# Expert phase: per-tile staging of the second bias in its own SBUF ring, with the semaphore counts and weight-prefetch waits reworked

A Trainium2 kernel in raw Bass, reviewed for correctness before it was run.

## The reference

~~~python
import numpy as np
import jax
import jax.numpy as jnp
def _softmax(x, axis=-1):
    return jax.nn.softmax(x, axis=axis)
def _gelu(x):
    return jax.nn.gelu(x, approximate=True)
def _silu(x):
    return jax.nn.silu(x)
def _sigmoid(x):
    return jax.nn.sigmoid(x)
def _layernorm(x, axis=-1, eps=1e-05):
    m = jnp.mean(x, axis=axis, keepdims=True)
    v = jnp.var(x, axis=axis, keepdims=True)
    return (x - m) / jnp.sqrt(v + eps)
def _scatter_add(tgt, idx, src, axis=0):
    return tgt.at[idx].add(src)
def _segment_sum(src, seg, n):
    return jax.ops.segment_sum(src, seg, n)
kernel_name = 'mk_gnn_resnorm_d2_gnn_r8_46cb7a'
def setup_inputs(seed: int=0):
    np.random.seed(seed)
    _w = jnp.asarray
    def _rec_inputs():
        import jax
        import jax.numpy as jnp
        _gk = jax.random.key(seed)
        x = -0.0003713 + 1 * jax.random.normal(jax.random.fold_in(_gk, 1), (6250, 256), jnp.float32)
        _s = jax.random.randint(jax.random.fold_in(_gk, 2), (50000,), 0, 6250, jnp.int32)
        _d = jax.random.randint(jax.random.fold_in(_gk, 3), (50000,), 0, 6250, jnp.int32)
        _loop = jnp.arange(6250, dtype=jnp.int32)
        src = jnp.concatenate([_s, _d, _loop])
        dst = jnp.concatenate([_d, _s, _loop])
        _o = jnp.argsort(dst, stable=True)
        src = src[_o]
        dst = dst[_o]
        return (x, src, dst)
    x, src, dst = _rec_inputs()
    def _L0_gnn_setup():
        import jax, jax.numpy as jnp
        import numpy as np
        N, M, E = (6250, 1250, 62500)
        IN_CH, OUT_CH, HEADS = (256, 32, 8)
        NEG_SLOPE = 0.2
        EPS = 1e-16
        key = jax.random.key(seed)
        k1, k2, k3, k4, k5, k6 = jax.random.split(key, 6)
        x = jax.random.normal(k1, (N, IN_CH), dtype=jnp.float32)
        node_idx = jax.random.randint(k2, (E,), 0, N, dtype=jnp.int32)
        edge_idx = jax.random.randint(k3, (E,), 0, M, dtype=jnp.int32)
        hyperedge_index = jnp.stack([node_idx, edge_idx], axis=0)
        hyperedge_attr = jax.random.normal(k4, (M, IN_CH), dtype=jnp.float32)
        W = jax.random.normal(k5, (IN_CH, HEADS * OUT_CH), dtype=jnp.float32) / np.sqrt(IN_CH)
        att = jax.random.normal(k6, (1, HEADS, 2 * OUT_CH), dtype=jnp.float32) / np.sqrt(2 * OUT_CH)
        return {'x': x, 'hyperedge_index': hyperedge_index, 'hyperedge_attr': hyperedge_attr, 'W': W, 'att': att}
    _L0_gnn_all = _L0_gnn_setup()
    _L0_gnn_in = {k: v for k, v in _L0_gnn_all.items() if k in ('hyperedge_attr', 'W', 'att')}
    del _L0_gnn_all
    def _L1_gnn_setup():
        import jax, jax.numpy as jnp
        import numpy as np
        N_NODES = 2048
        N_EDGES = 32768
        D_IN = 256
        D = 256
        H = 512
        E = 64
        TOP_K = 2
        CAP = 1024
        BN_EPS = 1e-05
        def _moe_ff(x, Wg, bg, w1, b1, w2, b2):
            N = x.shape[0]
            logits = x @ Wg + bg
            vals, idx = jax.lax.top_k(logits, TOP_K)
            gates = jax.nn.softmax(vals, axis=-1)
            e_flat = idx.reshape(-1)
            g_flat = gates.reshape(-1)
            tok = jnp.arange(N * TOP_K) // TOP_K
            order = jnp.argsort(e_flat)
            e_s, tok_s, g_s = (e_flat[order], tok[order], g_flat[order])
            counts = jnp.bincount(e_flat, length=E)
            offs = jnp.concatenate([jnp.zeros((1,), counts.dtype), jnp.cumsum(counts)[:-1]])
            rank = jnp.arange(N * TOP_K) - offs[e_s]
            valid = rank < CAP
            slot = jnp.where(valid, e_s * CAP + rank, E * CAP)
            buf = jnp.zeros((E * CAP + 1, D), x.dtype).at[slot].set(x[tok_s])
            h = buf[:E * CAP].reshape(E, CAP, D)
            h1 = jax.nn.gelu(jnp.einsum('ecd,edh->ech', h, w1) + b1[:, None, :], approximate=False)
            h2 = jnp.einsum('ech,ehd->ecd', h1, w2) + b2[:, None, :]
            out_buf = h2.reshape(E * CAP, D)
            y_s = jnp.where(valid[:, None], out_buf[jnp.minimum(slot, E * CAP - 1)], 0.0)
            return jnp.zeros((N, D), x.dtype).at[tok_s].add(g_s[:, None] * y_s)
        def _forward(feats, W_gc, b_gc, W_res, b_res, Wg, bg, w1, b1, w2, b2, gamma, beta, src, dst):
            n = feats.shape[0]
            ones = jnp.ones((src.shape[0],), feats.dtype)
            deg_out = jnp.clip(jax.ops.segment_sum(ones, src, num_segments=n), 1.0)
            deg_in = jnp.clip(jax.ops.segment_sum(ones, dst, num_segments=n), 1.0)
            h = feats * jax.lax.rsqrt(deg_out)[:, None]
            m = jax.ops.segment_sum(h[src], dst, num_segments=n) * jax.lax.rsqrt(deg_in)[:, None]
            gc = m @ W_gc + b_gc
            x = gc + (feats @ W_res + b_res)
            core = _moe_ff(x, Wg, bg, w1, b1, w2, b2)
            y = x + core
            mean = jnp.mean(y, axis=0)
            var = jnp.mean((y - mean) ** 2, axis=0)
            return (y - mean) * jax.lax.rsqrt(var + BN_EPS) * gamma + beta
        key = jax.random.key(seed)
        ks = jax.random.split(key, 16)
        s = lambda d: 1.0 / np.sqrt(d)
        inp = {'feats': jax.random.normal(ks[0], (N_NODES, D_IN), jnp.float32), 'W_gc': jax.random.normal(ks[1], (D_IN, D), jnp.float32) * s(D_IN), 'b_gc': jnp.zeros((D,), jnp.float32), 'W_res': jax.random.normal(ks[2], (D_IN, D), jnp.float32) * s(D_IN), 'b_res': jnp.zeros((D,), jnp.float32), 'Wg': jax.random.normal(ks[3], (D, E), jnp.float32) * s(D), 'bg': jnp.zeros((E,), jnp.float32), 'w1': jax.random.normal(ks[4], (E, D, H), jnp.float32) * s(D), 'b1': jnp.zeros((E, H), jnp.float32), 'w2': jax.random.normal(ks[5], (E, H, D), jnp.float32) * s(H), 'b2': jnp.zeros((E, D), jnp.float32), 'gamma': jnp.ones((D,), jnp.float32), 'beta': jnp.zeros((D,), jnp.float32), 'src': jax.random.randint(ks[6], (N_EDGES,), 0, N_NODES), 'dst': jax.random.randint(ks[7], (N_EDGES,), 0, N_NODES)}
        return inp
    _L1_gnn_all = _L1_gnn_setup()
    _L1_gnn_in = {k: v for k, v in _L1_gnn_all.items() if k in ('W_gc', 'b_gc', 'W_res', 'b_res', 'Wg', 'bg', 'w1', 'b1', 'w2', 'b2', 'gamma', 'beta')}
    del _L1_gnn_all
    return {'x': x, 'src': src, 'dst': dst, 'L0_gnn_hyperedge_attr': _L0_gnn_in['hyperedge_attr'], 'L0_gnn_W': _L0_gnn_in['W'], 'L0_gnn_att': _L0_gnn_in['att'], 'L1_gnn_W_gc': _L1_gnn_in['W_gc'], 'L1_gnn_b_gc': _L1_gnn_in['b_gc'], 'L1_gnn_W_res': _L1_gnn_in['W_res'], 'L1_gnn_b_res': _L1_gnn_in['b_res'], 'L1_gnn_Wg': _L1_gnn_in['Wg'], 'L1_gnn_bg': _L1_gnn_in['bg'], 'L1_gnn_w1': _L1_gnn_in['w1'], 'L1_gnn_b1': _L1_gnn_in['b1'], 'L1_gnn_w2': _L1_gnn_in['w2'], 'L1_gnn_b2': _L1_gnn_in['b2'], 'L1_gnn_gamma': _L1_gnn_in['gamma'], 'L1_gnn_beta': _L1_gnn_in['beta']}
def reference(x, src, dst, L0_gnn_hyperedge_attr, L0_gnn_W, L0_gnn_att, L1_gnn_W_gc, L1_gnn_b_gc, L1_gnn_W_res, L1_gnn_b_res, L1_gnn_Wg, L1_gnn_bg, L1_gnn_w1, L1_gnn_b1, L1_gnn_w2, L1_gnn_b2, L1_gnn_gamma, L1_gnn_beta):
    import jax
    import jax.numpy as jnp
    def _L0_gnn_ref(x, hyperedge_index, hyperedge_attr, W, att):
        import jax, jax.numpy as jnp
        import numpy as np
        N, M, E = (6250, 1250, 62500)
        IN_CH, OUT_CH, HEADS = (256, 32, 8)
        NEG_SLOPE = 0.2
        EPS = 1e-16
        node = hyperedge_index[0]
        edge = hyperedge_index[1]
        num_nodes = x.shape[0]
        num_edges = hyperedge_attr.shape[0]
        xh = (x @ W).reshape(num_nodes, HEADS, OUT_CH)
        eh = (hyperedge_attr @ W).reshape(num_edges, HEADS, OUT_CH)
        x_i = xh[node]
        x_j = eh[edge]
        alpha = jnp.sum(jnp.concatenate([x_i, x_j], axis=-1) * att, axis=-1)
        alpha = jax.nn.leaky_relu(alpha, NEG_SLOPE)
        amax = jax.ops.segment_max(alpha, node, num_segments=num_nodes)
        alpha = jnp.exp(alpha - amax[node])
        asum = jax.ops.segment_sum(alpha, node, num_segments=num_nodes)
        alpha = alpha / (asum[node] + EPS)
        ones = jnp.ones((node.shape[0],), dtype=x.dtype)
        D = jax.ops.segment_sum(ones, node, num_segments=num_nodes)
        Dinv = jnp.where(D > 0, 1.0 / D, 0.0)
        B = jax.ops.segment_sum(ones, edge, num_segments=num_edges)
        Binv = jnp.where(B > 0, 1.0 / B, 0.0)
        msg1 = Binv[edge][:, None, None] * alpha[:, :, None] * x_i
        out_e = jax.ops.segment_sum(msg1, edge, num_segments=num_edges)
        msg2 = Dinv[node][:, None, None] * alpha[:, :, None] * out_e[edge]
        out_n = jax.ops.segment_sum(msg2, node, num_segments=num_nodes)
        return out_n.reshape(num_nodes, HEADS * OUT_CH)
    def _L1_gnn_ref(feats, W_gc, b_gc, W_res, b_res, Wg, bg, w1, b1, w2, b2, gamma, beta, src, dst):
        import jax, jax.numpy as jnp
        import numpy as np
        N_NODES = 2048
        N_EDGES = 32768
        D_IN = 256
        D = 256
        H = 512
        E = 64
        TOP_K = 2
        CAP = 1024
        BN_EPS = 1e-05
        def _moe_ff(x, Wg, bg, w1, b1, w2, b2):
            N = x.shape[0]
            logits = x @ Wg + bg
            vals, idx = jax.lax.top_k(logits, TOP_K)
            gates = jax.nn.softmax(vals, axis=-1)
            e_flat = idx.reshape(-1)
            g_flat = gates.reshape(-1)
            tok = jnp.arange(N * TOP_K) // TOP_K
            order = jnp.argsort(e_flat)
            e_s, tok_s, g_s = (e_flat[order], tok[order], g_flat[order])
            counts = jnp.bincount(e_flat, length=E)
            offs = jnp.concatenate([jnp.zeros((1,), counts.dtype), jnp.cumsum(counts)[:-1]])
            rank = jnp.arange(N * TOP_K) - offs[e_s]
            valid = rank < CAP
            slot = jnp.where(valid, e_s * CAP + rank, E * CAP)
            buf = jnp.zeros((E * CAP + 1, D), x.dtype).at[slot].set(x[tok_s])
            h = buf[:E * CAP].reshape(E, CAP, D)
            h1 = jax.nn.gelu(jnp.einsum('ecd,edh->ech', h, w1) + b1[:, None, :], approximate=False)
            h2 = jnp.einsum('ech,ehd->ecd', h1, w2) + b2[:, None, :]
            out_buf = h2.reshape(E * CAP, D)
            y_s = jnp.where(valid[:, None], out_buf[jnp.minimum(slot, E * CAP - 1)], 0.0)
            return jnp.zeros((N, D), x.dtype).at[tok_s].add(g_s[:, None] * y_s)
        def _forward(feats, W_gc, b_gc, W_res, b_res, Wg, bg, w1, b1, w2, b2, gamma, beta, src, dst):
            n = feats.shape[0]
            ones = jnp.ones((src.shape[0],), feats.dtype)
            deg_out = jnp.clip(jax.ops.segment_sum(ones, src, num_segments=n), 1.0)
            deg_in = jnp.clip(jax.ops.segment_sum(ones, dst, num_segments=n), 1.0)
            h = feats * jax.lax.rsqrt(deg_out)[:, None]
            m = jax.ops.segment_sum(h[src], dst, num_segments=n) * jax.lax.rsqrt(deg_in)[:, None]
            gc = m @ W_gc + b_gc
            x = gc + (feats @ W_res + b_res)
            core = _moe_ff(x, Wg, bg, w1, b1, w2, b2)
            y = x + core
            mean = jnp.mean(y, axis=0)
            var = jnp.mean((y - mean) ** 2, axis=0)
            return (y - mean) * jax.lax.rsqrt(var + BN_EPS) * gamma + beta
        return _forward(feats, W_gc, b_gc, W_res, b_res, Wg, bg, w1, b1, w2, b2, gamma, beta, src, dst)
    edge_index = jnp.stack([src, dst])
    x = _layernorm(x + _L0_gnn_ref(x, edge_index, L0_gnn_hyperedge_attr, L0_gnn_W, L0_gnn_att), axis=-1)
    x = _layernorm(x + _L1_gnn_ref(x, L1_gnn_W_gc, L1_gnn_b_gc, L1_gnn_W_res, L1_gnn_b_res, L1_gnn_Wg, L1_gnn_bg, L1_gnn_w1, L1_gnn_b1, L1_gnn_w2, L1_gnn_b2, L1_gnn_gamma, L1_gnn_beta, src, dst), axis=-1)
    return x
_drawn_inputs = setup_inputs
def setup_inputs(seed=0):
    import zlib
    import numpy as np
    out = dict(_drawn_inputs(seed))
    spreads = {'L1_gnn_b_gc': (0.0, 0.1),
     'L1_gnn_b_res': (0.0, 0.1),
     'L1_gnn_bg': (0.0, 0.1),
     'L1_gnn_b1': (0.0, 0.1),
     'L1_gnn_b2': (0.0, 0.1),
     'L1_gnn_gamma': (1.0, 0.2),
     'L1_gnn_beta': (0.0, 0.1)}
    factors = {'L0_gnn_hyperedge_attr': 8.0, 'L0_gnn_W': 5.096, 'L0_gnn_att': 8.0}
    for name, (base, spread) in spreads.items():
        noise = np.random.default_rng([zlib.crc32(name.encode()), seed]).standard_normal(out[name].shape)
        drawn = base * np.exp(spread * noise) if base else spread * noise
        out[name] = jnp.asarray(drawn.astype(out[name].dtype))
    for name, factor in factors.items():
        out[name] = (out[name] * factor).astype(out[name].dtype)
    return out
~~~

## The kernel before

This version passed the check below.

Parts that the change does not touch are left out, as marked.

~~~python
from contextlib import ExitStack
import concourse.bass as bass
from concourse import mybir
F32 = mybir.dt.float32
F16 = mybir.dt.float16
BF16 = mybir.dt.bfloat16
I32 = mybir.dt.int32
I16 = mybir.dt.int16
ALU = mybir.AluOpType
ACT = mybir.ActivationFunctionType
X = mybir.AxisListType.X
P = 128
NODES, FEAT = 6250, 256
NTILE = -(-NODES // P)
LAST = NODES - (NTILE - 1) * P
EDGES = 106250
STEP = 17
EFULL = EDGES // P
EREST = EDGES - P * EFULL
ECOLS = EFULL + 1
ECOL = -(-ECOLS // 2) * 2
PAIR = 2 * P
NT = -(-2 * (EDGES // PAIR + NTILE) // 16) * 16
NTM = 4 * P
NTT = -(-(EDGES // P + NTILE) // 16) * 16
NTTM = 7 * P
HEADS, CH = 8, 32
HYPER = 1250
HC = HYPER + 1
HCH = 10
SKIP = float(1 << 20)
BANK = 512
EPS_LN = 1e-5
EXPERTS, HID, CAP = 64, 512, 1024
MT = (2 * NODES) // P + EXPERTS
SLOTS = EXPERTS * CAP
ZCOLS = 2048
assert SLOTS * FEAT % (P * ZCOLS) == 0 and NT // 2 <= NTM
MIDDLE = float(29 * 2048)
EQA = NTILE * FEAT * 2 // ECOL
# ... lines 41 to 65 left out
PER = 7
HALVES = 5
EARLY = PER * NTILE
class EdgeScatter:
# ... lines 70 to 72 left out
    def on(self, pool):
        self.pool, self.bound = pool, pool.to_reg(P * NTT - 1)
        return self
    def columns(self, first, last):
        for c in range(first, last):
            g = self.n // STEP % 2
            if self.n % STEP == 0 and self.landed[g]:
                self.pool.wait_ge(self.done[g], self.landed[g])
            self.pool.indirect_dma_start(self.table[:, :], bass.IndirectOffsetOnAxis(ap=self.slot[:, c:c + 1], axis=0),
                                         self.pay[:, c, :], None, bounds_check=self.bound,
                                         oob_is_err=False).then_inc(self.done[g], 16)
            self.landed[g] += 16
            self.n += 1
# ... lines 86 to 91 left out
def phase_rank(nc, k):
    with ExitStack() as ctx:
        sb = lambda n, s, d: ctx.enter_context(nc.sbuf_tensor(n, s, d))
        ps = lambda n, s, d: ctx.enter_context(nc.psum_tensor(n, s, d))
        sem = k.sem
        HIGH = 64
        ROWS = HIGH + NTILE
# ... lines 99 to 121 left out
        T = ps("column_totals", [P, 2 * BANK], F32)
        V = ps("slots_by_bucket", [P, 2, 2 * BANK], F32)
# ... lines 124 to 145 left out
        def _(sp):
# ... lines 147 to 151 left out
            for j in range(2):
                sp.dma_start(k.tab[j, :].rearrange("(p t) -> p t", p=P), tabi[0][:, j, :]).then_inc(s_out, 16)
            sp.dma_start(k.tabD[0, :].rearrange("(p t) -> p t", p=P), tabi[1][:, :]).then_inc(s_out, 16)
            sp.wait_ge(s_out, stored)
# ... lines 156 to 187 left out
        def _(pe):
            pe.wait_ge(s_const, 9)
            pe.wait_ge(s_u16, 1)
            for j in range(2):
# ... lines 192 to 202 left out
                for b in range(NTILE):
# ... lines 204 to 206 left out
                    for c, w in halves:
                        v = V[:, n % 2, c:c + w]
                        pe.matmul(v, upper16[:, :], eq[b][:, c:c + w], start=True, stop=False)
                        last = pe.matmul(v, sel[:, b, :], offp[:, c:c + w], start=False, stop=True)
                    last.then_inc(s_v, 1)
        @block.vector
# ... lines 213 to 281 left out
def phase_project(nc, k):
    with ExitStack() as ctx:
        sb = lambda n, s, d: ctx.enter_context(nc.sbuf_tensor(n, s, d))
        ps = lambda n, s, d: ctx.enter_context(nc.psum_tensor(n, s, d))
        sem = k.sem
        RING = 16
        ROUNDS = ECOL // RING
        HEAD = ECOL - (NTILE // 2) * 2 * RING
        HNT = NT // 2
        W = sb("W", [P, 2, FEAT], F32)
# ... lines 292 to 364 left out
        def _(pe):
# ... lines 366 to 372 left out
            def place(n, r):
                pe.wait_ge(s_oh, n * 2 + 2)
                pe.sem_inc(idle["pe"], 1)
                for q in range(2):
                    for g in range(2):
                        last = pe.matmul(pl[:, 2 * q + g, 0:HNT], ohp[:, r, q, :], oht[:, r, g * HNT:(g + 1) * HNT],
                                         start=False, stop=True, skip_group_check=True)
                last.then_inc(s_pl, 1)
            def transpose(u, loaded):
# ... lines 382 to 421 left out
        def _(dve):
# ... lines 423 to 425 left out
            dve.memset(oht[:, 0, :], 0.0).then_inc(s_xz, 1)
            def onehots(first, last):
                with dve.Fori(first, last) as i:
                    for r in range(RING):
                        n = i * RING + r
# ... lines 431 to 458 left out
def phase_count(nc, k):
    with ExitStack() as ctx:
        sb = lambda n, s, d: ctx.enter_context(nc.sbuf_tensor(n, s, d))
        sem = k.sem
        Q, U = 4, 5
        edges = k.edgesS
        tab = sb("tabrow", [1, NTM], I32)
        ohn = sb("onehot_node", [P, U, Q, P], BF16)
        ohe = sb("onehot_edge", [P, U, Q, HC], BF16)
# ... lines 468 to 472 left out
        run = ctx.enter_context(nc.psum_tensor("running", [P, 3 * BANK], F32))
# ... lines 474 to 489 left out
        BLOCKS = NT // Q
# ... lines 491 to 493 left out
        def _(sp):
            sp.dma_start(tab[:, :], k.tab[0:1, :]).then_inc(s_in, 16)
            sp.wait_ge(s_z, 7)
            sp.dma_start(k.DS.rearrange("(p t) c -> p t c", p=P), fill[:, :, :]).then_inc(s_fill, 16)
            sp.wait_ge(s_in, loaded)
            with sp.Fori(0, NT // Q) as i:
                for q in range(Q // 2):
                    bucket = sp.value_load(tab[0:1, bass.ds(i * (Q // 2) + q, 1)], min_val=0, max_val=NTILE)
                    sp.wait_ge(s_evac, bucket + 1)
                    sp.sem_inc(s_go, 1)
# ... lines 504 to 548 left out
        def _(pe):
# ... lines 550 to 555 left out
            def count(n, u):
                for q in range(Q):
# ... lines 558 to 561 left out
                    for c, w in banks(0, HC):
                        last = pe.matmul(run[:, c:c + w], ohn[:, u, q, :], ohe[:, u, q, c:c + w], start=False,
                                         stop=True, skip_group_check=True)
                    last.then_inc(s_mm, 1)
# ... lines 566 to 573 left out
        def _(act):
# ... lines 575 to 578 left out
            def snapshot(b, u, used):
                ends = act.value_load(k.ends[0:1, bass.ds(b, 1)], min_val=1, max_val=NT)
                act.wait_ge(s_mm, ends + 1)
                if used is not None:
                    act.wait_ge(s_diff[u], used)
                act.sem_inc(idle["act"], 1)
# ... lines 585 to 587 left out
            def negate(b, u, stored):
                if stored is not None:
                    act.wait_ge(s_LC[1 - u], stored)
                act.activation(lc[:, 1 - u, :], snap[:, u, :], ACT.Copy, scale=-1.0).then_inc(s_prev, 1)
            def logs(b, u, added, joined):
# ... lines 593 to 595 left out
                act.wait_ge(s_ln, b * 2 + 1)
                if joined is not None:
                    act.wait_ge(s_join[u], joined)
                act.sem_inc(idle["act"], 1)
# ... lines 600 to 622 left out
def phase_softmax(nc, k):
    with ExitStack() as ctx:
        sb = lambda n, s, d: ctx.enter_context(nc.sbuf_tensor(n, s, d))
        ps = lambda n, s, d: ctx.enter_context(nc.psum_tensor(n, s, d))
        sem = k.sem
        HALF = HEADS // 2
        CEIL = 1e28
# ... lines 630 to 643 left out
        OE = ps("OE", [P, 2, 3 * BANK], F32)
# ... lines 645 to 675 left out
        def _(pool):
            scatter = k.targets.on(pool)
            for h in range(2 * NTILE):
                if h:
                    pool.wait_ge(s_pm, h + 2)
                first = min(EARLY + h * HALVES, ECOLS)
                scatter.columns(first, min(first + HALVES, ECOLS))
            scatter.finish()
        @block.vector
        def _(dve):
# ... lines 686 to 731 left out
            def bucket(i, u, loaded):
                half(i, u, 0, True, loaded)
                half(i, u, 1, True, None)
            half(0, 0, 0, False, 16)
            half(0, 0, 1, True, None)
            with dve.Fori(0, NTILE // 2) as i:
# ... lines 738 to 753 left out
        def _(act):
# ... lines 755 to 760 left out
            def lower(i, u, h, used):
                if used is not None:
                    act.wait_ge(s_x, used)
                    act.sem_inc(idle["act"], 1)
# ... lines 765 to 805 left out
            for h in range(HALF):
                lower(0, 0, h, None)
            bucket(0, 0, False, True)
            with act.Fori(0, NTILE // 2 - 1) as i:
                bucket(i * 2 + 1, 1, True, True)
                bucket(i * 2 + 2, 0, True, True)
            bucket(NTILE - 2, 1, True, True)
            bucket(NTILE - 1, 0, True, False)
            keep(NTILE - 1, 0)
        @block.tensor
        def _(pe):
# ... lines 817 to 823 left out
            with pe.Fori(0, NTILE) as i:
                for g in range(2):
                    pe.wait_ge(s_xs, i * 2 + g + 1)
                    pe.sem_inc(idle["pe"], 1)
                    for c, w in banks(0, HYPER):
                        for j in range(HALF):
                            h = g * HALF + j
                            last = pe.matmul(OE[CH * j:CH * j + CH, g, c:c + w], xs[:, h, :], Pb[:, h, c:c + w],
                                             start=False, stop=True, skip_group_check=True)
                    last.then_inc(s_pm, 1)
def phase_messages_back(nc, k):
    with ExitStack() as ctx:
        sb = lambda n, s, d: ctx.enter_context(nc.sbuf_tensor(n, s, d))
        ps = lambda n, s, d: ctx.enter_context(nc.psum_tensor(n, s, d))
        sem = k.sem
        Q, B = 4, 4
        NI = NT // Q
        ROW = FEAT + HEADS
# ... lines 842 to 844 left out
        edges = k.edgesS
        tab = sb("tabrowS", [1, NTM], I32)
        idx = sb("idxS", [P, NT], I32)
        oh = sb("ohS", [P, B, Q, P], F32)
# ... lines 849 to 882 left out
        def _(sp):
            sp.dma_start(Rl[:, :], k.total[:, 0:HYPER]).then_inc(s_in, 16)
            sp.dma_start(tab[:, :], k.tab[1:2, :]).then_inc(s_in, 16)
            sp.wait_ge(s_oe, HCH // 2 + 1)
            sp.dma_start(k.OEB.rearrange("(c p) n -> p c n", p=P), oeb[:, :, :]).then_inc(s_tb, 16)
# ... lines 888 to 959 left out
        def _(act):
# ... lines 961 to 967 left out
            def buckets(n, u):
                at = [act.value_load(tab[0:1, bass.ds(n * (Q // 2) + q, 1)], min_val=0, max_val=NTILE - 1) for q in range(Q // 2)]
                act.wait_ge(s_U, n + 1)
                act.sem_inc(idle["act"], 1)
# ... lines 972 to 1001 left out
        def _(dve):
# ... lines 1003 to 1042 left out
            def buckets(n):
                return [dve.value_load(tab[0:1, bass.ds(n * (Q // 2) + g, 1)], min_val=0, max_val=NTILE - 1) for g in range(Q // 2)]
            def add(n, u, at):
                for g in range(Q // 2):
# ... lines 1047 to 1082 left out
def phase_first_norm(nc, k):
    with ExitStack() as ctx:
        sb = lambda n, s, d: ctx.enter_context(nc.sbuf_tensor(n, s, d))
        ps = lambda n, s, d: ctx.enter_context(nc.psum_tensor(n, s, d))
        sem = k.sem
        K = 7
        NR = NTILE // K
        Wc = sb("W_gc_in", [P, 2, FEAT], F32)
        XB = 4
# ... lines 1092 to 1231 left out
def phase_gather(nc, k):
    with ExitStack() as ctx:
        sb = lambda n, s, d: ctx.enter_context(nc.sbuf_tensor(n, s, d))
        ps = lambda n, s, d: ctx.enter_context(nc.psum_tensor(n, s, d))
        sem = k.sem
        Q, B = 4, 4
        edges, tab, idx = k.edgesT, k.tabT, k.idxT
        oh = sb("ohT", [P, B, Q, P], F32)
        rows = sb("rows", [P, B, Q, FEAT + 1], F32)
# ... lines 1241 to 1266 left out
        NI = NTT // Q
# ... lines 1268 to 1296 left out
        def _(pe):
# ... lines 1298 to 1310 left out
            with pe.Fori(0, NTILE) as i:
# ... lines 1312 to 1321 left out
                pe.sem_inc(idle["pe"], 1)
                pe.matmul(pX[:, 0:FEAT], k.ones[0:2, :], bias[:, :], start=True, stop=False)
                for c in range(2):
                    last = pe.matmul(pX[:, 0:FEAT], xT[:, c, :], Wr[:, c, :], start=False, stop=(c == 1))
                last.then_inc(s_rmm, 1)
                sums(i, 2)
# ... lines 1328 to 1348 left out
        def _(dve):
# ... lines 1350 to 1355 left out
            def add(n, u, more):
                to = [dve.value_load(tab[0:1, bass.ds(n * Q + q, 1)], min_val=0, max_val=NTILE - 1) for q in range(Q)]
                for q in range(Q):
                    m = k.big2[:, bass.ds(to[q], 1), :].rearrange("p a n -> p (a n)")
# ... lines 1360 to 1370 left out
            for u in range(B):
                add(NI - B + u, u, False)
def phase_route(nc, k):
    with ExitStack() as ctx:
        sb = lambda n, s, d: ctx.enter_context(nc.sbuf_tensor(n, s, d))
        ps = lambda n, s, d: ctx.enter_context(nc.psum_tensor(n, s, d))
        sem = k.sem
        G, E = 7, EXPERTS
        NR = NTILE // G
# ... lines 1380 to 1384 left out
        L = sb("L", [P, G, E], F32)
        M = sb("M", [P, G, E], F32)
        pos = sb("pos", [P, G, E], F32)
        A = [sb("A0", [P, NTILE, E], F32), sb("A1", [P, NTILE, E], F32)]
        T = sb("T", [P, 2, G, E], F32)
        cum = sb("cum", [P, 2, G + 1, E], F32)
        v = sb("v", [P, 2, NTILE], F32)
        first = sb("first", [P, G], F32)
        rowmask = sb("rowmask", [P, 1], F32)
        padskip = sb("padskip", [P, 1], F32)
# ... lines 1395 to 1407 left out
        t2i = sb("t2i", [P, 2, 2], I32)
        b1r = sb("b1r", [EXPERTS, HID], F32)
        p3 = ps("p3", [P, 2, BANK], F32)
        pL = ps("pL", [P, 2, BANK], F32)
# ... lines 1412 to 1459 left out
        def _(pool):
# ... lines 1461 to 1467 left out
            for r in range(NR):
                pool.wait_ge(s_idx, r + 1)
                for t in range(r * G, (r + 1) * G):
                    for j in range(2):
                        pool.indirect_dma_start(k.xbuf[:, :], bass.IndirectOffsetOnAxis(ap=sidx[:, t, j:j + 1], axis=0),
                                                k.big2[:, t, 0:FEAT], None, bounds_check=bound,
                                                oob_is_err=False).then_inc(s_sc, 16)
            pool.wait_ge(s_sc, 32 * NTILE)
        @block.tensor
        def _(pe):
# ... lines 1478 to 1494 left out
            def ranks(r):
# ... lines 1496 to 1498 left out
                if r >= 2:
                    pe.wait_ge(s_prf, r - 1)
                pe.matmul(pR[:, u, 0:G * E], k.upper[:, :], flat(T[:, u, :, :]), start=True, stop=False)
                pe.matmul(pR[:, u, 0:G * E], k.ones[:, :], flat(cum[:, u, 0:G, :]), start=False, stop=True).then_inc(s_pr, 1)
            turn(0)
            for r in range(NR + 1):
# ... lines 1505 to 1531 left out
        def _(dve):
# ... lines 1533 to 1551 left out
            def choose(r):
# ... lines 1553 to 1556 left out
                for j in range(2):
# ... lines 1558 to 1560 left out
                    o(dve.scalar_tensor_tensor(M[:, :, :], M[:, :, :], 1024.0, num, ALU.mult, ALU.add))
                    o(dve.tensor_reduce(first[:, :], M[:, :, :], X, ALU.min))
                    o(dve.tensor_tensor(A[j][:, r * G:(r + 1) * G, :], num, wide(first[:, :]), ALU.is_equal))
                    if j == 0:
                        o(dve.scalar_tensor_tensor(L[:, :, :], A[0][:, r * G:(r + 1) * G, :], -1e30, L[:, :, :], ALU.mult, ALU.add))
                    if r == NR - 1:
                        o(dve.tensor_scalar(A[j][:, NTILE - 1, :], A[j][:, NTILE - 1, :], rowmask[:, :], None, ALU.mult))
                o(dve.tensor_tensor(T[:, u, :, :], A[0][:, r * G:(r + 1) * G, :], A[1][:, r * G:(r + 1) * G, :], ALU.add))
                if r:
                    o(dve.tensor_copy(cum[:, u, 0, :], cum[:, 1 - u, G, :]))
                for i in range(G):
                    o(dve.tensor_tensor(cum[:, u, i + 1, :], cum[:, u, i, :], T[:, u, i, :], ALU.add))
                dve.sem_inc(s_A, 1)
            def place(r):
                u = r % 2
                rank = pR[:, u, 0:G * E].rearrange("p (i e) -> p i e", e=E)
                dve.wait_ge(s_pr, r + 1)
                o(dve.tensor_scalar(M[:, :, :], rank, float(CAP), SKIP, ALU.is_ge, ALU.mult))
                o(dve.tensor_tensor(pos[:, :, :], rank, along(ebase[:, :]), ALU.add))
                dve.sem_inc(s_prf, 1)
                o(dve.tensor_tensor(pos[:, :, :], pos[:, :, :], M[:, :, :], ALU.add))
                for j in range(2):
                    o(dve.tensor_tensor(M[:, :, :], A[j][:, r * G:(r + 1) * G, :], pos[:, :, :], ALU.mult))
                    o(dve.tensor_reduce(slot[:, r * G:(r + 1) * G, j], M[:, :, :], X, ALU.add))
                if r == NR - 1:
                    o(dve.tensor_scalar(slot[:, NTILE - 1, :], slot[:, NTILE - 1, :], padskip[:, :], None, ALU.add))
                dve.tensor_copy(sidx[:, r * G:(r + 1) * G, :], slot[:, r * G:(r + 1) * G, :]).then_inc(s_idx, 1)
            mix(0)
            for r in range(NR):
                if r + 1 < NR:
                    mix(r + 1)
                choose(r)
                if r:
                    place(r - 1)
            o(dve.tensor_tensor(v[:, 1, :], v[:, 1, :], v[:, 0, :], ALU.subtract))
            dve.sem_inc(s_dv, 1)
            place(NR - 1)
            dve.wait_ge(s_tot, 1)
            o(dve.tensor_scalar(e3[:, 0, :], pS[:, 0:E], float(CAP), float(P - 1), ALU.min, ALU.add))
            o(dve.tensor_copy(e3i[:, :], e3[:, 0, :]))
            o(dve.tensor_scalar(e3i[:, :], e3i[:, :], 7, None, ALU.arith_shift_right))
            o(dve.tensor_copy(e3[:, 0, :], e3i[:, :]))
            o(dve.tensor_tensor_scan(e3[:, 1, :], k.ones[:, 0:E], e3[:, 0, :], 0.0, ALU.mult, ALU.add))
            o(dve.tensor_tensor(cmp2[:, :, :], e3[:, 1, :].unsqueeze(1).to_broadcast([P, 2, E]),
                                tn2[:, :].unsqueeze(2).to_broadcast([P, 2, E]), ALU.is_le))
            o(dve.tensor_reduce(er[:, :], cmp2[:, :, :], X, ALU.add))
            o(dve.tensor_tensor(cmp2[:, :, :], cmp2[:, :, :], e3[:, 0, :].unsqueeze(1).to_broadcast([P, 2, E]), ALU.mult))
            o(dve.tensor_reduce(sr[:, :], cmp2[:, :, :], X, ALU.add))
            o(dve.tensor_scalar(t2f[:, 0, :], er[:, :], float(E - 1), None, ALU.min))
            o(dve.tensor_tensor(sr[:, :], tn2[:, :], sr[:, :], ALU.subtract))
            o(dve.scalar_tensor_tensor(t2f[:, 1, :], er[:, :], float(CAP // P), sr[:, :], ALU.mult, ALU.add))
            o(dve.tensor_scalar(t2f[:, 1, :], t2f[:, 1, :], float(SLOTS // P), None, ALU.min))
            o(dve.tensor_copy(t2i[:, :, :], t2f[:, :, :]))
            dve.sem_inc(s_tab, 1)
            o(dve.tensor_copy(k.eends[:, :], e3[:, 1, :]))
            dve.wait_ge(s_ex, 1)
            o(dve.tensor_scalar(k.gate[:, 0, :], k.gate[:, 1, :], 1.0, None, ALU.add))
            o(dve.reciprocal(k.gate[:, 0, :], k.gate[:, 0, :]))
            o(dve.tensor_tensor(k.gate[:, 1, :], k.gate[:, 1, :], k.gate[:, 0, :], ALU.mult))
            o(dve.tensor_scalar(low[:, :, :], slot[:, :, :], float(SLOTS), None, ALU.is_lt))
            o(dve.tensor_tensor(k.gate[:, :, :], k.gate[:, :, :], low[:, :, :].rearrange("p i j -> p j i"), ALU.mult))
            o(dve.tensor_tensor(e3[:, 2, :], e3[:, 1, :], e3[:, 0, :], ALU.subtract))
            o(dve.scalar_tensor_tensor(e3[:, 3, :], e3[:, 2, :], float(P), ebase[:, :], ALU.mult, ALU.subtract))
            for j in range(2):
                o(dve.tensor_tensor(A[j][:, :, :], A[j][:, :, :], e3[:, 3, :].unsqueeze(1).to_broadcast([P, NTILE, E]), ALU.mult))
                o(dve.tensor_reduce(move[:, :, j], A[j][:, :, :], X, ALU.add))
            o(dve.tensor_tensor(slot[:, :, :], slot[:, :, :], move[:, :, :], ALU.add))
            o(dve.tensor_tensor(k.gidx[:, :, :], slot[:, :, :], low[:, :, :], ALU.mult))
            dve.wait_ge(s_bt, 1)
            o(dve.tensor_copy(k.b1T[:, :, :].rearrange("p c e -> p (c e)"), p3[:, 0, 0:HID // P * E]))
def phase_experts(nc, k):
    with ExitStack() as ctx:
        sb = lambda n, s, d: ctx.enter_context(nc.sbuf_tensor(n, s, d))
        ps = lambda n, s, d: ctx.enter_context(nc.psum_tensor(n, s, d))
        sem = k.sem
        HK = HID // P
        B, NB = 4, 4
        tab, b1T = k.etabr, k.b1T
        w1r = sb("w1_resident", [P, NB, 2, HID], F32)
        w2r = sb("w2_resident", [P, NB, HK, FEAT], F32)
        b2r = sb("b2_resident", [P, NB, FEAT], F32)
        w1 = sb("w1", [P, 2, 2, HID], F32)
        w2 = sb("w2", [P, 2, HK, FEAT], F32)
        xt = sb("xt", [P, B, FEAT], F32)
        xT = sb("xTe", [P, 2, 2, P], F32)
        hT = sb("hT", [P, 2, HK, P], F32)
        y = sb("ye", [P, 2, FEAT], F32)
        pT = ps("pTe", [P, 2, BANK], F32)
        pH = ps("pH", [P, 2, HK, P], F32)
        pY = ps("pY", [P, 2, BANK], F32)
        s_ld = [sem("expert_loaded%d" % b) for b in range(NB)]
        s_ready = sem("experts_ready")
        s_c1 = sem("first_weights_copied")
        s_c2 = sem("second_weights_copied")
        s_lx = [sem("expert_rows_loaded%d" % b) for b in range(B)]
        s_tr = sem("xt_transposed")
        s_xT = sem("xTe_ready")
        s_h = sem("hidden_summed")
        s_g = sem("gelu_ready")
        s_y = sem("outputs_summed")
        s_yc = sem("outputs_copied")
        s_st = [sem("outputs_stored0"), sem("outputs_stored1")]
        idle = k.idle
        block = ctx.enter_context(nc.Block())
        @block.sync
        def _(sp):
            for e in range(EXPERTS):
                u = e % NB
                if e >= NB:
                    end = sp.value_load(k.eends[0:1, e - NB:e - NB + 1], min_val=0, max_val=MT)
                    sp.wait_ge(s_c1, end + 1)
                    sp.sem_inc(idle["sp"], 1)
                    sp.wait_ge(s_c2, end + 1)
                    sp.sem_inc(idle["sp"], 1)
                sp.dma_start(w1r[:, u, :, :], k.w1[e, :, :].rearrange("(c p) n -> p c n", p=P)).then_inc(s_ld[u], 16)
                sp.dma_start(w2r[:, u, :, :], k.w2[e, :, :].rearrange("(c p) n -> p c n", p=P)).then_inc(s_ld[u], 16)
                if e >= NB:
                    sp.wait_ge(s_yc, end + 2)
                    sp.sem_inc(idle["sp"], 1)
                sp.dma_start(b2r[:, u, :], k.b2[e, :].partition_broadcast(P)).then_inc(s_ld[u], 16)
                if e:
                    sp.wait_ge(s_ld[(e - 1) % NB], 48 * ((e - 1) // NB + 1))
                    sp.sem_inc(s_ready, 1)
            sp.wait_ge(s_ld[(EXPERTS - 1) % NB], 48 * ((EXPERTS - 1) // NB + 1))
            sp.sem_inc(s_ready, 1)
        @block.tensor
        def _(pe):
            pe.sem_inc(s_y, B)
            pe.sem_inc(s_h, 2)
            def turn(t, w, loaded):
                u = w % 2
                pe.wait_ge(s_lx[w], loaded)
                pe.wait_ge(s_xT, t + 1)
                pe.sem_inc(idle["pe"], 1)
                for c in range(2):
                    last = pe.transpose(pT[:, u, c * P:(c + 1) * P], xt[:, w, c * P:(c + 1) * P], k.ident[:, :])
                last.then_inc(s_tr, 1)
            def hidden(t, w):
                u = w % 2
                pe.wait_ge(s_c1, t + 2)
                pe.wait_ge(s_xT, t + 3)
                pe.wait_ge(s_g, t + 1)
                pe.sem_inc(idle["pe"], 1)
                for c in range(HK):
                    for d in range(2):
                        last = pe.matmul(pH[:, u, c, :], w1[:, u, d, c * P:(c + 1) * P], xT[:, u, d, :],
                                         start=(d == 0), stop=(d == 1))
                last.then_inc(s_h, 1)
            def outputs(t, w):
                u = w % 2
                pe.wait_ge(s_yc, t + 1)
                pe.wait_ge(s_c2, t + 2)
                pe.wait_ge(s_g, t + 3)
                pe.sem_inc(idle["pe"], 1)
                for c in range(HK):
                    last = pe.matmul(pY[:, u, 0:FEAT], hT[:, u, c, :], w2[:, u, c, :], start=(c == 0), stop=(c == HK - 1))
                last.then_inc(s_y, 1)
            def step(t, u, i, turning, hiding):
                if turning:
                    turn(t + 2, (u + 2) % B, i * 16 + (32 if u + 2 >= B else 16))
                if hiding:
                    hidden(t + 1, (u + 1) % B)
                outputs(t, u)
            turn(0, 0, 16)
            turn(1, 1, 16)
            hidden(0, 0)
            with pe.Fori(0, MT // B - 1) as i:
                for u in range(B):
                    step(i * B + u, u, i, True, True)
            for t in range(MT // B * B - B, MT):
                step(t, t % B, t // B, t + 2 < MT, t + 1 < MT)
        @block.scalar
        def _(act):
            act.sem_inc(s_g, 2)
            act.sem_inc(s_c2, 1)
            def body(t, u, i):
                e = act.value_load(tab[0:1, bass.ds(t, 1)], min_val=0, max_val=EXPERTS - 1)
                act.wait_ge(s_ready, e + 1)
                act.wait_ge(s_y, t + B - 1)
                act.sem_inc(idle["act"], 1)
                act.activation(w2[:, u % 2, :, :], w2r[:, bass.ds(e % NB, 1), :, :].rearrange("p a c n -> p (a c) n"),
                               ACT.Copy).then_inc(s_c2, 1)
                act.wait_ge(s_h, t + 3)
                act.sem_inc(idle["act"], 1)
                for c in range(HK):
                    last = act.activation(hT[:, u % 2, c, :], pH[:, u % 2, c, :], ACT.Gelu, bias=b1T[:, c, bass.ds(e, 1)])
                last.then_inc(s_g, 1)
            with act.Fori(0, MT // B) as i:
                for u in range(B):
                    body(i * B + u, u, i)
            body(MT - 1, 0, MT // B)
        @block.vector
        def _(dve):
            dve.sem_inc(s_xT, 2)
            dve.sem_inc(s_yc, 2)
            dve.sem_inc(s_c1, 1)
            def weights(t, u):
                e = dve.value_load(tab[0:1, bass.ds(t, 1)], min_val=0, max_val=EXPERTS - 1)
                dve.wait_ge(s_ready, e + 1)
                dve.wait_ge(s_h, t + 1)
                dve.sem_inc(idle["dve"], 1)
                dve.tensor_copy(w1[:, u % 2, :, :], w1r[:, bass.ds(e % NB, 1), :, :].rearrange("p a c n -> p (a c) n")).then_inc(s_c1, 1)
            def rows(t, u):
                dve.wait_ge(s_tr, t + 1)
                dve.wait_ge(s_h, t + 1)
                dve.tensor_copy(xT[:, u % 2, :, :].rearrange("p c n -> p (c n)"), pT[:, u % 2, 0:FEAT]).then_inc(s_xT, 1)
            def outputs(t, u, stored):
                e = dve.value_load(tab[0:1, bass.ds(t, 1)], min_val=0, max_val=EXPERTS - 1)
                dve.wait_ge(s_y, t + B + 1)
                dve.sem_inc(idle["dve"], 1)
                if stored is not None:
                    dve.wait_ge(s_st[u % 2], stored)
                    dve.sem_inc(idle["dve"], 1)
                dve.tensor_tensor(y[:, u % 2, :], pY[:, u % 2, 0:FEAT], b2r[:, bass.ds(e % NB, 1), :].rearrange("p a n -> p (a n)"),
                                  ALU.add).then_inc(s_yc, 1)
            for t in range(2):
                rows(t, t)
                weights(t, t)
            for t in range(B):
                rows(t + 2, t)
                weights(t + 2, t + 2)
                outputs(t, t, 16 * (t // 2) if t >= 2 else None)
            with dve.Fori(1, MT // B - 1) as i:
                for u in range(B):
                    rows(i * B + u + 2, u)
                    weights(i * B + u + 2, u + 2)
                    outputs(i * B + u, u, i * (8 * B) + 16 * (u // 2))
            for t in range(MT // B * B - B, MT):
                if t + 2 < MT:
                    rows(t + 2, t)
                    weights(t + 2, t + 2)
                outputs(t, t, 16 * (t // 2))
        @block.gpsimd
        def _(pool):
            def load(t, u):
                at = pool.value_load(tab[0:1, bass.ds(t + 2 * P, 1)], min_val=0, max_val=SLOTS // P)
                pool.dma_start(xt[:, u, :], k.xbuf[bass.ds(at * P, P), :]).then_inc(s_lx[u], 16)
            def store(t, u):
                pool.wait_ge(s_yc, t + 3)
                pool.sem_inc(idle["pool"], 1)
                pool.dma_start(k.ybuf[bass.ds(t * P, P), :], y[:, u % 2, :]).then_inc(s_st[u % 2], 16)
            for t in range(B):
                load(t, t)
            with pool.Fori(0, MT // B - 1) as i:
                for u in range(B):
                    t = i * B + u
                    pool.wait_ge(s_tr, t + 1)
                    pool.sem_inc(idle["pool"], 1)
                    load(t + B, u)
                    store(t, u)
            for t in range(MT // B * B - B, MT):
                if t + B < MT:
                    pool.wait_ge(s_tr, t + 1)
                    load(t + B, t % B)
                store(t, t)
            for r in range(2):
                pool.wait_ge(s_st[r], 16 * ((MT + 1 - r) // 2))
def phase_last_norm(nc, k):
    with ExitStack() as ctx:
        sb = lambda n, s, d: ctx.enter_context(nc.sbuf_tensor(n, s, d))
        ps = lambda n, s, d: ctx.enter_context(nc.psum_tensor(n, s, d))
        sem = k.sem
        K, B, S = 7, 6, 4
        NR = NTILE // K
        rows = sb("crows", [P, B, 2, FEAT], F32)
        sq = sb("squares", [P, S, FEAT], F32)
        mask = sb("maskL", [P, P], F32)
        gb = sb("gb", [P, 2, FEAT], F32)
        shift = sb("shift", [P, FEAT], F32)
        mean = sb("meanL", [P, FEAT], F32)
        scale = sb("scaleL", [P, FEAT], F32)
        offset = sb("offsetL", [P, FEAT], F32)
        st = sb("row_statsL", [P, NTILE, 6], F32)
        mv = sb("mean_varL", [P, NTILE, 2], F32)
        rstd = sb("rstdL", [P, NTILE], F32)
        nmr = sb("minus_mean", [P, NTILE], F32)
        pc = ps("pc", [P, 3, BANK], F32)
        s_in, loaded = k.inputs(32)
        s_mask = sem("maskL_ready")
        s_g = [sem("y_gathered%d" % b) for b in range(B)]
        s_add = sem("y_added")
        s_y = sem("first_rows_ready")
        s_p = sem("first_rows_summed")
        s_f = sem("y_shifted")
        s_sq = sem("squares_ready")
        s_sum = sem("columns_summed")
        s_v = sem("column_variance_ready")
        s_r = sem("column_deviation_ready")
        s_off = sem("offset_ready")
        s_xo = sem("offset_added")
        s_rv = sem("row_variance_ready")
        s_rd = sem("row_deviation_ready")
        s_n = sem("row_scale_ready")
        s_o = sem("chunk_ready")
        s_out, stored = k.stores(16 * (NR + 1))
        block = ctx.enter_context(nc.Block())
        @block.sync
        def _(sp):
# ... lines 1859 to 1979 left out
PHASES = [phase_rank, phase_project, phase_count, phase_softmax, phase_messages_back, phase_first_norm, phase_gather, phase_route,
          phase_experts, phase_last_norm]
def gnn_resnorm_kernel(nc, x, src, dst, attr, W, att, W_gc, b_gc, W_res, b_res, Wg, bg, w1, b1, w2, b2, gamma, beta, out):
    with ExitStack() as ctx:
        k = Ctx()
        k.x, k.src, k.dst, k.attr, k.W, k.att, k.out = x, src, dst, attr, W, att, out
        k.W_gc, k.b_gc, k.W_res, k.b_res, k.Wg, k.bg = W_gc, b_gc, W_res, b_res, Wg, bg
        k.w1, k.b1, k.w2, k.b2, k.gamma, k.beta = w1, b1, w2, b2, gamma, beta
        k.sem = lambda n: ctx.enter_context(nc.semaphore(n))
        early = []
        def early_sem(n):
            early.append(nc.alloc_semaphore(name=n))
# ... lines 1992 to 1996 left out
        k.dram = lambda n, s, d: nc.dram_tensor(n, s, d, kind="Internal").ap()
        sb = lambda n, s, d: ctx.enter_context(nc.sbuf_tensor(n, s, d))
        k.DS = k.dram("slots_by_target", (P * NTT, 2), F32)
        k.tab = k.dram("tile_tables", (2, NTM), I32)
        k.tabD = k.dram("tile_table_by_target", (1, NTTM), I32)
        k.LC = k.dram("negative_log_counts", (NTILE, P, HC), F32)
# ... lines 2003 to 2023 left out
        with sort:
            k.oeT = sort.enter_context(nc.sbuf_tensor("oeT", [P, 2, HCH * P], F32))
            k.edgesS = sort.enter_context(nc.sbuf_tensor("edgesS", [P, NT, 2], F32))
            with ExitStack() as edges:
                eb = lambda n, s, d: edges.enter_context(nc.sbuf_tensor(n, s, d))
# ... lines 2029 to 2033 left out
                with ExitStack() as sources:
                    ub = lambda n, s, d: sources.enter_context(nc.sbuf_tensor(n, s, d))
# ... lines 2036 to 2049 left out
        with ExitStack() as targets:
            tb = lambda n, s, d: targets.enter_context(nc.sbuf_tensor(n, s, d))
# ... lines 2052 to 2056 left out
        k.etabr = sb("expert_table_row", [1, 4 * P], I32)
        k.b1T = sb("b1T", [P, HID // P, EXPERTS], F32)
        k.eends = sb("expert_tile_ends", [P, EXPERTS], I32)
        for phase in PHASES[7:]:
            phase(nc, k)
_INS = ["x", "src", "dst", "L0_gnn_hyperedge_attr", "L0_gnn_W", "L0_gnn_att", "L1_gnn_W_gc", "L1_gnn_b_gc",
        "L1_gnn_W_res", "L1_gnn_b_res", "L1_gnn_Wg", "L1_gnn_bg", "L1_gnn_w1", "L1_gnn_b1", "L1_gnn_w2",
        "L1_gnn_b2", "L1_gnn_gamma", "L1_gnn_beta"]
def kernel(**inputs):
# ... lines 2066 to 2068 left out
    from concourse.bass_utils import run_bass_kernel_spmd as _run
    nc = _bacc.Bacc("TRN2", target_bir_lowering=False, num_devices=1)
    arrays, args = {}, []
    for name in _INS:
        a = _np.ascontiguousarray(inputs[name])
        arrays[f"in_{name}_dram"] = a
        args.append(nc.dram_tensor(f"in_{name}_dram", a.shape, _mybir.dt.from_np(a.dtype), kind="ExternalInput").ap())
    args.append(nc.dram_tensor("out_0_dram", (NODES, FEAT), F32, kind="ExternalOutput").ap())
# ... lines 2077 to 2080 left out
~~~

## The change

The output bias of an expert was read straight from the resident slot `b2r` when a tile's outputs were evacuated, so a slot could be refilled only after the last output of its expert. The change copies the bias into a four-deep ring `b2` next to the `w1` copy, early in the tile's life. The loader then needs only the copy counts `s_c1` and `s_c2` before it refills a slot. The evacuation add uses a static operand and no longer loads the expert number.

~~~diff
--- before.py
+++ after.py
@@ -1640,8 +1640,9 @@
         w2r = sb("w2_resident", [P, NB, HK, FEAT], F32)
         b2r = sb("b2_resident", [P, NB, FEAT], F32)
         w1 = sb("w1", [P, 2, 2, HID], F32)
         w2 = sb("w2", [P, 2, HK, FEAT], F32)
+        b2 = sb("b2", [P, B, FEAT], F32)
         xt = sb("xt", [P, B, FEAT], F32)
         xT = sb("xTe", [P, 2, 2, P], F32)
         hT = sb("hT", [P, 2, HK, P], F32)
         y = sb("ye", [P, 2, FEAT], F32)
@@ -1667,17 +1668,14 @@
             for e in range(EXPERTS):
                 u = e % NB
                 if e >= NB:
                     end = sp.value_load(k.eends[0:1, e - NB:e - NB + 1], min_val=0, max_val=MT)
-                    sp.wait_ge(s_c1, end + 1)
+                    sp.wait_ge(s_c1, end * 2 + 1)
                     sp.sem_inc(idle["sp"], 1)
                     sp.wait_ge(s_c2, end + 1)
                     sp.sem_inc(idle["sp"], 1)
                 sp.dma_start(w1r[:, u, :, :], k.w1[e, :, :].rearrange("(c p) n -> p c n", p=P)).then_inc(s_ld[u], 16)
                 sp.dma_start(w2r[:, u, :, :], k.w2[e, :, :].rearrange("(c p) n -> p c n", p=P)).then_inc(s_ld[u], 16)
-                if e >= NB:
-                    sp.wait_ge(s_yc, end + 2)
-                    sp.sem_inc(idle["sp"], 1)
                 sp.dma_start(b2r[:, u, :], k.b2[e, :].partition_broadcast(P)).then_inc(s_ld[u], 16)
                 if e:
                     sp.wait_ge(s_ld[(e - 1) % NB], 48 * ((e - 1) // NB + 1))
                     sp.sem_inc(s_ready, 1)
@@ -1696,9 +1694,9 @@
                     last = pe.transpose(pT[:, u, c * P:(c + 1) * P], xt[:, w, c * P:(c + 1) * P], k.ident[:, :])
                 last.then_inc(s_tr, 1)
             def hidden(t, w):
                 u = w % 2
-                pe.wait_ge(s_c1, t + 2)
+                pe.wait_ge(s_c1, t * 2 + 3)
                 pe.wait_ge(s_xT, t + 3)
                 pe.wait_ge(s_g, t + 1)
                 pe.sem_inc(idle["pe"], 1)
                 for c in range(HK):
@@ -1753,33 +1751,35 @@
         def _(dve):
             dve.sem_inc(s_xT, 2)
             dve.sem_inc(s_yc, 2)
             dve.sem_inc(s_c1, 1)
-            def weights(t, u):
+            def weights(t, u, first=False):
                 e = dve.value_load(tab[0:1, bass.ds(t, 1)], min_val=0, max_val=EXPERTS - 1)
                 dve.wait_ge(s_ready, e + 1)
                 dve.wait_ge(s_h, t + 1)
                 dve.sem_inc(idle["dve"], 1)
                 dve.tensor_copy(w1[:, u % 2, :, :], w1r[:, bass.ds(e % NB, 1), :, :].rearrange("p a c n -> p (a c) n")).then_inc(s_c1, 1)
+                if not first:
+                    dve.wait_ge(s_yc, t - 1)
+                    dve.sem_inc(idle["dve"], 1)
+                dve.tensor_copy(b2[:, u % B, :], b2r[:, bass.ds(e % NB, 1), :].rearrange("p a n -> p (a n)")).then_inc(s_c1, 1)
             def rows(t, u):
                 dve.wait_ge(s_tr, t + 1)
                 dve.wait_ge(s_h, t + 1)
                 dve.tensor_copy(xT[:, u % 2, :, :].rearrange("p c n -> p (c n)"), pT[:, u % 2, 0:FEAT]).then_inc(s_xT, 1)
             def outputs(t, u, stored):
-                e = dve.value_load(tab[0:1, bass.ds(t, 1)], min_val=0, max_val=EXPERTS - 1)
                 dve.wait_ge(s_y, t + B + 1)
-                dve.sem_inc(idle["dve"], 1)
                 if stored is not None:
                     dve.wait_ge(s_st[u % 2], stored)
                     dve.sem_inc(idle["dve"], 1)
-                dve.tensor_tensor(y[:, u % 2, :], pY[:, u % 2, 0:FEAT], b2r[:, bass.ds(e % NB, 1), :].rearrange("p a n -> p (a n)"),
+                dve.tensor_tensor(y[:, u % 2, :], pY[:, u % 2, 0:FEAT], b2[:, u % B, :],
                                   ALU.add).then_inc(s_yc, 1)
             for t in range(2):
                 rows(t, t)
-                weights(t, t)
+                weights(t, t, True)
             for t in range(B):
                 rows(t + 2, t)
-                weights(t + 2, t + 2)
+                weights(t + 2, t + 2, t + 2 < B)
                 outputs(t, t, 16 * (t // 2) if t >= 2 else None)
             with dve.Fori(1, MT // B - 1) as i:
                 for u in range(B):
                     rows(i * B + u + 2, u)
~~~

## The check

The check is the build for the chip, then a run in the instruction-level simulator with its race detector on. The run must end, and the outputs must be finite and agree with the reference within bounds. The ways it can end:

A. it passes
B. a data race: two accesses to the same memory (SBUF, PSUM or DRAM) that nothing orders, a PSUM bank conflict among them
C. a semaphore race: a wait that different increments can meet, or an increment or clear that is not ordered with a wait and can change what the wait sees
D. deadlock or hang: instructions wait on each other for ever, whether the build finds the cycle, the simulator stops, or the run times out
E. NaN or inf turns up in an output or on the way
F. wrong values: finite, but they differ from the reference by more than the check allows
G. a read of memory that was never written or still holds another tile's data, or an access out of bounds
H. the build refuses the kernel: no space, an operand or instruction that the hardware rules do not allow, or a check of the builder such as low-precision accumulation
I. the chip stops the program with an error

## The review, before the run

The constants are `MT` = 12500 // 128 + 64 = 161, `B` = `NB` = 4 and `MT // B` = 40.

**Counts on `s_c1`.** It starts at 1 and each `weights(t)` now adds 2. It holds 2t+2 after the `w1` copy and 2t+3 after the `b2` copy.
- `hidden` waits for `t * 2 + 3`, which is both copies of its tile.
- The loader waits for `end * 2 + 1`, which is both copies of every tile up to end-1.
- These are the only two waiters and both were rescaled. All increments come from VectorE in order, so no other increment can meet a wait early.

**Refilling `b2r`.** The removed wait on `s_yc` protected the read in `outputs`. That read is now the second copy in `weights`, and `end * 2 + 1` covers it. The `b2r` DMA follows that wait in the loader's program order. Padding tiles use expert 63, whose slot is never refilled.

**First use of `b2r`.** `s_ready` rises only after 48 per round on `s_ld`, which counts all three loads. The copy sits behind `dve.wait_ge(s_ready, e + 1)`.

**Overwriting the `b2` ring.** Tile t writes slot t % 4, last read by `outputs(t-4)`. `s_yc` starts at 2 and `outputs(n)` brings it to n+3, so `outputs(t-4)` gives t-1. The wait `dve.wait_ge(s_yc, t - 1)` is exact. Tiles 0 to 3 skip it through `first`, and their slots have no earlier reader. Tile 4 waits for 3, which is `outputs(0)`.

**Reading `b2`.** The Trainium skill's VectorE page says that program order alone does not make a same-engine read-after-write safe. Here a chain exists. The `b2` copy raises `s_c1`, `hidden(t)` waits for it, and TensorE's `outputs(t)` raises `s_y` to t+5. The VectorE add waits for `t + B + 1`, the same t+5.

**Slot indices.** In the loop `weights(i*B+u+2, u+2)` uses (u+2) % 4, which is the tile number mod 4. `outputs(i*B+u, u)` reads slot u. The tail tiles 156 to 160 pass t itself, so `t % B` agrees.

**Deadlock.**
- The new VectorE wait needs `outputs(t-4)`. VectorE issues `outputs(t-3)` before `weights(t)`, so the wait cannot close a cycle.
- For `s_ready >= e+1` the loader needs copies for experts up to e-3. All those tiles are below t, and their `w1` and `b2` copies precede `weights(t)`.
- If experts e-2 and e-1 are empty, `s_c2` must cover tile t-1. ScalarE then needs `s_y >= t+2`, which is TensorE's `outputs(t-3)`. That needs `outputs(t-5)` on VectorE, already issued, and `hidden(t-2)`, whose copies are done.
- Dropping the `s_yc` wait removes a dependency from the loader and adds none.

**Waits and `idle`.** In `outputs` one `sem_inc(idle["dve"], 1)` was dropped. With `stored` set, two waits precede one `idle` increment, as in `turn`. Without it (tiles 0 and 1) a single static wait precedes a static add, as in `place` of the route phase. The new copy with a register offset has its wait followed by `idle`, except where no wait exists.

**Expressions and operands.** `t - 1` on a loop expression is like `t + B - 1` on ScalarE. The new copy's dynamic slice of `b2r` is the one the old add used. The add takes one PSUM and one SBUF input. All tiles are F32, so values are unchanged.

**PSUM.** The waits that guard `pT`, `pH` and `pY` against overwriting are equivalent to the old ones.

**Space.** `b2` adds 4 KiB per partition. The phase's own SBUF tensors come to 16+16+4+8+8+4+4+2+4+2 = 68 KiB. The skill's SBUF page gives about 208 KiB usable. Two node-sized buffers of about 50 KiB and the small tables would still fit. The persistent allocations are only partly shown, so this place deserves the least trust.

Chances: A 93%, B 2%, C 1%, D 1%, E 0.3%, F 0.7%, G 0.5%, H 1.3%, I 0.2%.

Forecast: A.

## The result

The version passed the check. It also gave the right result on a Trainium2 chip.

## An earlier try

An earlier version of this change failed with a data race:

~~~text
RaceCondition: Single-core race (core 0)
WRITE(b2) without proper synchronization with prior op READ(b2) which is DVE instruction #8645, but this WRITE is only synchronized with DVE instructions through #8644.
Prior Instruction I-17721 : DVE TensorTensor wait:S[outputs_summed]>=5 out=[dt.float32@ye_set:[[512, 128], [1, 256]]] in=[dt.float32@pY_set:[[1024, 128], [1, 256]], dt.float32@b2_set:[[1024, 128], [1, 256]]] op=AluOpType.add  update:S[outputs_copied]++1
Current Instruction I-17783 : DVE TensorCopy out=[dt.float32@b2_set:[[1024, 128], [1, 256]]] in=[dt.float32@b2_resident_set:R[DVE_tmp_17788][[1024, 128], [1, 256]]]  update:S[first_weights_copied]++1
~~~

From that version to this one:

~~~diff
--- before.py
+++ after.py
@@ -1746,42 +1746,45 @@
             with act.Fori(0, MT // B) as i:
                 for u in range(B):
                     body(i * B + u, u, i)
             body(MT - 1, 0, MT // B)
         @block.vector
         def _(dve):
             dve.sem_inc(s_xT, 2)
             dve.sem_inc(s_yc, 2)
             dve.sem_inc(s_c1, 1)
-            def weights(t, u):
+            def weights(t, u, first=False):
                 e = dve.value_load(tab[0:1, bass.ds(t, 1)], min_val=0, max_val=EXPERTS - 1)
                 dve.wait_ge(s_ready, e + 1)
                 dve.wait_ge(s_h, t + 1)
                 dve.sem_inc(idle["dve"], 1)
                 dve.tensor_copy(w1[:, u % 2, :, :], w1r[:, bass.ds(e % NB, 1), :, :].rearrange("p a c n -> p (a c) n")).then_inc(s_c1, 1)
+                if not first:
+                    dve.wait_ge(s_yc, t - 1)
+                    dve.sem_inc(idle["dve"], 1)
                 dve.tensor_copy(b2[:, u % B, :], b2r[:, bass.ds(e % NB, 1), :].rearrange("p a n -> p (a n)")).then_inc(s_c1, 1)
             def rows(t, u):
                 dve.wait_ge(s_tr, t + 1)
                 dve.wait_ge(s_h, t + 1)
                 dve.tensor_copy(xT[:, u % 2, :, :].rearrange("p c n -> p (c n)"), pT[:, u % 2, 0:FEAT]).then_inc(s_xT, 1)
             def outputs(t, u, stored):
                 dve.wait_ge(s_y, t + B + 1)
                 if stored is not None:
                     dve.wait_ge(s_st[u % 2], stored)
                     dve.sem_inc(idle["dve"], 1)
                 dve.tensor_tensor(y[:, u % 2, :], pY[:, u % 2, 0:FEAT], b2[:, u % B, :],
                                   ALU.add).then_inc(s_yc, 1)
             for t in range(2):
                 rows(t, t)
-                weights(t, t)
+                weights(t, t, True)
             for t in range(B):
                 rows(t + 2, t)
-                weights(t + 2, t + 2)
+                weights(t + 2, t + 2, t + 2 < B)
                 outputs(t, t, 16 * (t // 2) if t >= 2 else None)
             with dve.Fori(1, MT // B - 1) as i:
                 for u in range(B):
                     rows(i * B + u + 2, u)
                     weights(i * B + u + 2, u + 2)
                     outputs(i * B + u, u, i * (8 * B) + 16 * (u // 2))
             for t in range(MT // B * B - B, MT):
                 if t + 2 < MT:
                     rows(t + 2, t)
~~~

## Which parts matter

Each of these was run through the same check:

- the change without its part at lines 1671 to 1679 (from `sp.wait_ge(s_c1, end + 1)`) of the kernel before: failed with a data race ("RaceCondition: Single-core race (core 0) / WRITE(w1_resident) without proper synchronization with prior op READ(w1_resident) which is DVE instruction #8647, but this WRITE is only synchronized with DVE instructions through #8644. The current op is SDMA packets on HWDGE queue of SP (qSPDynamicHW) engines 0,1,2,3,4,5,6,7,8,9,10,11,12,13,14,15 (#277 on engine 0). / Prior Instruction I-17739 : DVE TensorCopy out=[dt.float32@w1_set+1024:[[2048, 128], [1, 1024]]] in=[dt.float32@w1_resident_set:R[DVE_tmp_17746][[4096, 128], [1, 1024]]]  update:S[first_weights_c")
- the change without its part at lines 1700 to 1700 (from `pe.wait_ge(s_c1, t + 2)`) of the kernel before: failed with a data race ("RaceCondition: Single-core race (core 0) / WRITE(w1) without proper synchronization with prior op READ(w1) which is PE instruction #14353, but this WRITE is only synchronized with PE instructions through #14342. / Prior Instruction I-17098 :  PE Matmult out=[dt.float32@pH_set+512:[[1024, 128], [1, 128]]] in=[dt.float32@xTe_set+256:[[512, 128], [1, 128]], dt.float32@w1_set+1024:[[2048, 128], [1, 128]]] start_tensor_calc=True stop_tensor_calc=False tile_size=(128, 128) tile_position=(0, 0) ")

## Why

**The `b2` ring (write after read).** Tile t writes slot t % 4, which `outputs(t-4)` read last. `s_yc` starts at 2, so `outputs(n)` brings it to n+3, and `dve.wait_ge(s_yc, t - 1)` waits for `outputs(t-4)`.

The earlier try lacked this wait and failed.
- Its prior instruction carries `wait:S[outputs_summed]>=5`. With `t + B + 1` that is `outputs(0)`.
- Its write goes to `b2` with no offset, which is slot 0. The next tile to use that slot is 4.
- Without the wait, `weights(4)` has `s_h >= 5`, which is `hidden(2)`. That needs the copies of tile 2, and on VectorE they stand just before `outputs(0)`.

This fits the report: the read is #8645, and the order is known only through #8644. Sharing one in-order engine was not accepted as an ordering. Tiles 0 to 3 skip the wait, as `t + 2 < B` is false first for tile 4; they may, because their slots have no earlier reader in the ring.

**Loader against the resident slots.** After `weights(t)`, `s_c1` is 2t+3. For the last tile of an expert, `end - 1`, that is `end * 2 + 1`, the count now waited for. It covers the `w1` copy and the `b2` copy, so `b2r` needs no wait on `s_yc`.

With the old waits kept, the run raced on `w1_resident`. The count `end + 1` is met about halfway: for `end` = 4 it asks for 5, which `weights(1)` already gives. The wait on `s_c2` still orders the copies up to tile `end - 2`, because ScalarE's earlier body waits for `hidden(end-2)`, but it does not order the `w1` copy of tile `end - 1`. The old `s_yc` wait could not help there, since it stands after the `w1r` and `w2r` loads. The message does not print `end`, but a read into `w1_set+1024` three VectorE instructions past #8644 fits the `w1` copy of tile 3, after `outputs(0)` and `rows(3)`.

**TensorE against `w1`.** `hidden(t)` waits for `t * 2 + 3`. With the old `t + 2`, `hidden(1)` waits for 3, and the second copy of tile 0 meets that. Its other waits are met by `rows(1)` and the initial `s_g`, so it may read `w1` slot 1 before `weights(1)` fills it.

The left-out run agrees.
- The reader starts at `w1_set+1024` and `pH_set+512`, the first matmul of an odd tile.
- It is 11 PE instructions past the last ordered one. From the last transpose of `turn(1)` there are 8 matmuls of `hidden(0)`, 2 transposes of `turn(2)`, then the first matmul of `hidden(1)`.
- `rows(1)`, which precedes `weights(1)`, waits for `turn(1)`.

The count assumes one instruction per call. Here the race is reported as a write after a read, though the fault is a consumer running ahead of its producer.

**`b2` copy before the add.** `hidden(t)` needs both copies of its tile. TensorE's `outputs(t)` follows it and raises `s_y` to t+5, which the VectorE add waits for. From tile 2 on, the wait on `s_st` for `store(t-2)` adds a second chain, because `outputs(t-2)` follows `weights(t)` on VectorE, provided that a wait for one VectorE instruction also covers those before it, as the report's "through #8644" counts it.

**No cycle.** In VectorE code order `outputs(t-4)` stands before `weights(t)`, so the new wait looks backward only.

**Not settled.** A loader count of `end * 2`, which would leave the last bias copy uncovered, was not run. Other routings were not run. The need for the new `idle` increment was not tested apart from its wait. The passing build settles that the extra 4 KiB per partition fits. Nothing shows whether the change is faster.

## On a chip

A simulator pass alone leaves real timing open; the skill's VectorE page reports stale same-engine reads on trn2 where no semaphore stands between writer and reader. Here the result states that this version also gave the right result on a Trainium2 chip. Nothing shown says how the three racing variants (the earlier try and the two left-out runs) would behave on one.

## The review in hindsight

The review was right, and its deciding step was the ring count: "Tile 4 waits for 3, which is `outputs(0)`." The earlier try raced on exactly that pair of accesses. The steps on `s_c1` were also the right ones. It worked out 2t+2 and 2t+3 after the two copies, listed both waiters, and found both rescaled; each left-out run shows one of them failing when it is not.

It checked the `b2` hazard in both directions, read after write and write after read, instead of trusting VectorE program order. Its argument for the dropped `s_yc` wait, that the `b2r` read moved into `weights` and is covered by `end * 2 + 1`, holds by the code. SBUF space, which it trusted least, was no problem. It did not notice the second chain through `s_st` for tiles from 2 on, but the conclusion did not need it.

## What to carry to other kernels

When an instruction is added that increments an existing semaphore, recompute every wait on that semaphore on all engines. The two runs with a stale count both raced. When a staging ring is added, find the last reader of each slot and a wait that proves it done, even if reader and writer share one in-order engine; the earlier try failed on that alone. Work the first reuse out with numbers, and check that any skipped waits stop exactly there.
